# A change to a kernel

A Trainium2 kernel in raw Bass. Each change is traced through the code before it is run; then its result is given, and at the end why.

## The inputs

From the reference program:

~~~python
kernel_name = 'mk_flamingo_gated_d4_seqx_r4_d1a5c8'
~~~

The reference program's inputs, by name, type and shape:

~~~text
x: float32 [2, 1024, 256]
ctx_1024: float32 [2, 64, 256]
fside_BxS2_0: float32 [2, 64]
mask_BxSxS2_ik1: int32 [2, 1024, 64]
g_xattn: float32 [4]
g_ffn: float32 [4]
L0_xattn_Wq: float32 [256, 256]
L0_xattn_Wk: float32 [256, 256]
L0_xattn_Wv: float32 [256, 256]
L0_xattn_Wo: float32 [256, 256]
L0_ffn_Wg: float32 [8, 256]
L0_ffn_W1: float32 [8, 256, 1024]
L0_ffn_b1: float32 [8, 1024]
L0_ffn_W2: float32 [8, 1024, 256]
L0_ffn_b2: float32 [8, 256]
L1_xattn_Wq: float32 [256, 256]
L1_xattn_Wk: float32 [256, 256]
L1_xattn_Wv: float32 [256, 256]
L1_xattn_Wo: float32 [256, 256]
L1_ffn_ln1_w: float32 [256]
L1_ffn_ln2_w: float32 [256]
L1_ffn_Wq: float32 [256, 256]
L1_ffn_bq: float32 [256]
L1_ffn_Wk: float32 [256, 64]
L1_ffn_bk: float32 [64]
L1_ffn_Wv: float32 [256, 64]
L1_ffn_bv: float32 [64]
L1_ffn_qn_w: float32 [16]
L1_ffn_kn_w: float32 [16]
L1_ffn_Wg: float32 [16, 16]
L1_ffn_bg: float32 [16]
L1_ffn_Wo: float32 [256, 256]
L1_ffn_bo: float32 [256]
L1_ffn_Wr: float32 [256, 8]
L1_ffn_br: float32 [8]
L1_ffn_W1: float32 [8, 256, 1024]
L1_ffn_b1: float32 [8, 1024]
L1_ffn_W2: float32 [8, 512, 256]
L1_ffn_b2: float32 [8, 256]
L2_xattn_Wq: float32 [256, 256]
L2_xattn_bq: float32 [256]
L2_xattn_Wk: float32 [256, 256]
L2_xattn_bk: float32 [256]
L2_xattn_Wv: float32 [256, 256]
L2_xattn_bv: float32 [256]
L2_ffn_weight_q: int8 [256, 256]
L2_ffn_weight_scale: float32 [256]
L2_ffn_bias: float32 [256]
L3_xattn_ln_media_w: float32 [256]
L3_xattn_ln_media_b: float32 [256]
L3_xattn_ln_lat_w: float32 [256]
L3_xattn_ln_lat_b: float32 [256]
L3_xattn_Wq: float32 [256, 512]
L3_xattn_Wk: float32 [256, 512]
L3_xattn_Wv: float32 [256, 512]
L3_xattn_Wout: float32 [512, 256]
L3_ffn_gate_w: float32 [16, 256]
L3_ffn_w1: float32 [16, 128, 256]
L3_ffn_w2: float32 [16, 256, 128]
L3_ffn_sfc1: float32 [512, 256]
L3_ffn_sfc2: float32 [512, 256]
L3_ffn_sfc3: float32 [256, 512]
~~~

## The kernel

This version passes the check below. Parts that the changes do not touch are left out, as marked.

~~~python
from contextlib import ExitStack
import numpy as np
import concourse.bass as bass
from concourse import mybir
ALU = mybir.AluOpType
ACT = mybir.ActivationFunctionType
AX = mybir.AxisListType
F32 = mybir.dt.float32
F32R = mybir.dt.float32r
BF16 = mybir.dt.bfloat16
I32 = mybir.dt.int32
U32 = mybir.dt.uint32
I8 = mybir.dt.int8
NT = 16
CAP = 538
NB1, NB3 = 23, 47
RXA = 34 * 128
# ... lines 18 to 20 left out
SML = {}
# ... lines 22 to 37 left out
        self.sem, self.n = sem, 0
def settle(e, own, ins):
    own.n += 1
    ins.then_inc(own.sem, 1)
    e.wait_ge(own.sem, own.n)
# ... lines 43 to 55 left out
def build(nc, d, out):
    with ExitStack() as ctx:
# ... lines 58 to 60 left out
        psum = ctx.enter_context(nc.psum_tensor("psum", [128, 8, 512], F32))
        def sem(name):
            return ctx.enter_context(nc.semaphore(name))
        def sems(name, n):
            return [sem(f"{name}{i}") for i in range(n)]
# ... lines 66 to 68 left out
        xb0, yb0 = dram("xb0", RXA), dram("yb0", 8 * CAP)
        xb1, yb1 = dram("xb1", NB1 * 128), dram("yb1", NB1 * 128)
        xb3, yb3 = dram("xb3", NB3 * 128), dram("yb3", NB3 * 128)
        def view(off, *dims, mem=arena):
            n = int(np.prod(dims))
            v = mem[:, off:off + n]
            if len(dims) == 1:
                return v
            names = "abcdef"[:len(dims)]
            return v.rearrange(f"p ({' '.join(names)}) -> p {' '.join(names)}",
                               **{k: s for k, s in zip(names, dims)})
# ... lines 80 to 82 left out
        XN = view(4096, NT, 256)
        oXT, oAW, oW, oR, oC = 8192, 12288, 16384, 32768, 49152
        XT = view(oXT, 2, 2048)
        oS = oC + NCST
        cst = lambda n: view(oC + CST[n][0], CST[n][1])
        sml = lambda n: view(oS + SML[n][0], SML[n][1])
# ... lines 89 to 105 left out
        xn = lambda t: XN[:, t, :]
# ... lines 107 to 112 left out
        s_x, s_bn, s_rs, s_xn = sem("x_tile"), sem("bn_stats"), sem("rstd"), sem("xn_tile")
        s_tp, s_xt = sem("turned"), sem("xt_cols")
        def mm(e, o, l, r, start, stop):
            return e.matmul(o, l, r, start=start, stop=stop, skip_group_check=True)
# ... lines 117 to 119 left out
        def pool_rstd(e, n, t, eps=1e-5, scale=1.0):
            e.wait_ge(s_bn, n)
            settle(e, pool, e.tensor_scalar(VE[:, t:t + 1], MV[:, t, 1:2], scale, eps, ALU.mult, ALU.add))
            e.tensor_tensor(RS[:, t:t + 1], VE[:, t:t + 1], cst("nhalf")[:, 0:1], ALU.pow).then_inc(s_rs, 1)
        def dve_norm(e, n, t, src=xs):
            e.wait_ge(s_rs, n)
            e.tensor_scalar(xn(t), src(t), MV[:, t, 0:1], RS[:, t:t + 1], ALU.subtract, ALU.mult).then_inc(s_xn, 1)
# ... lines 127 to 133 left out
        def pe_turn(e, r, i, need, src=xn):
            pt = psum[:, 6 + i % 2, :].rearrange("p (t k q) -> p t k q", t=2, k=2)
            e.wait_ge(*need)
            if i >= 2:
                e.wait_ge(s_xt, 8 * r + r // 7 + i - 1)
            for t in range(2):
                for k in range(2):
                    m = e.transpose(pt[:, t, k, :], src(2 * i + t)[:, 128 * k:128 * k + 128], ident)
            m.then_inc(s_tp, 1)
        def act_turn(e, r, i, cols=None):
            pt = psum[:, 6 + i % 2, :].rearrange("p (t k q) -> p t k q", t=2, k=2)
            ov = XT[:, :, 256 * i:256 * i + 256].rearrange("p k (t q) -> p t k q", t=2)
            e.wait_ge(s_tp, 8 * r + r // 7 + i + 1)
            if cols is None:
                e.activation(ov, pt, ACT.Copy).then_inc(s_xt, 1)
            else:
                for k in range(2):
                    m = e.activation(ov[:, :, k, :], pt[:, :, k, :], ACT.Identity, bias=cols[1][:, k:k + 1],
                                     scale=cols[0][:, k:k + 1])
                m.then_inc(s_xt, 1)
# ... lines 154 to 199 left out
        VP = view(oR + 6144, 2, 8, 34)
# ... lines 201 to 205 left out
        ON = view(oXT, 2, 256)
# ... lines 207 to 221 left out
        s_pv, s_on, s_to, s_ot, s_wo = sem("values"), sem("o_normed"), sem("o_turned"), sem("o_kept"), sem("o_prod")
# ... lines 223 to 277 left out
        def dve_heads(e, L):
# ... lines 279 to 294 left out
            for h in range(2):
                for b in range(2):
                    ov = (VP if L else VP0)[64 * h:64 * h + 64, b, :, 16 * h:16 * h + 16]
# ... lines 298 to 304 left out
        def dve_normalise(e, L, t, bank):
# ... lines 306 to 309 left out
            ov = ON[:, t % 2, :].rearrange("p (q h c) -> p q h c", q=8, h=2)
# ... lines 311 to 430 left out
        def pe_xattn(e, L):
            pe_heads(e, L)
            B = 16 * L
            for i in range(NT + 5):
# ... lines 435 to 458 left out
                if 0 <= t < NT:
                    e.wait_ge(s_ea, 16 * (L - 1) + t + 1)
                    e.wait_ge(s_ed, 16 * (L - 1) + t + 1)
                    if t:
                        e.wait_ge(s_on, PVB[L] + t)
# ... lines 464 to 466 left out
        def act_xattn(e, L):
            act_heads(e, L)
            for i in range(NT + 4):
                t = i - 2
                if 0 <= t < NT:
# ... lines 472 to 474 left out
                    e.activation(EV[:, t % 2, 0:4, :], psum[:, 4, :].rearrange("p (q n) -> p q n", q=4),
                                 ACT.Copy).then_inc(s_ea, 1)
# ... lines 477 to 485 left out
        def dve_xattn(e, L):
# ... lines 487 to 490 left out
            for i in range(NT + 5):
# ... lines 492 to 516 left out
                if 0 <= t < NT:
                    dve_normalise(e, L, t, 6)
                    if L == 2:
                        e.wait_ge(s_on, PVB[L] + t + 1)
                        e.scalar_tensor_tensor(out=xs(t), in0=ON[:, t % 2, :], scalar=TG[:, L:L + 1], in1=xs(t),
                                               op0=ALU.mult, op1=ALU.add).then_inc(s_x, 1)
                        dve_next_norm(e, 2 * L + 1, t)
        def pool_xattn(e, L):
            pool_heads(e, L)
            lag = 5 if L == 1 else 3
            for i in range(1, NT + lag):
# ... lines 528 to 532 left out
                t = i - lag
                if 0 <= t < NT:
                    pool_rstd(e, 16 * (2 * L + 1) + t + 1, t)
        s_lg, s_gx, s_ge = sem("logits"), sem("gate_args"), sem("gate_exps")
        s_scan, s_rk, s_tot = sem("scanned"), sem("ranks"), sem("totals")
        s_slot, s_er, s_sct = sem("slots"), sem("block_experts"), sems("scattered", 3)
        s_gth = sems("gathered", 8)
        def pe_logits(e, r, t, PL, w, E):
            e.wait_ge(s_xt, 8 * r + r // 7 + t // 2 + 1)
            for k in range(2):
                m = mm(e, PL[:, t, :], XT[:, k, 128 * t:128 * t + 128], w[:, E * k:E * k + E], k == 0, k == 1)
            if t == NT - 1:
                m.then_inc(s_lg, 1)
        def pe_turn_logits(e, r, need, src, w, E):
            PL = psum[:, 0, 0:NT * E].rearrange("p (t e) -> p t e", t=NT)
            for i in range(9):
                if i < 8:
                    pe_turn(e, r, i, need(i), src)
                if i:
                    pe_logits(e, r, 2 * i - 2, PL, w, E)
                    pe_logits(e, r, 2 * i - 1, PL, w, E)
# ... lines 554 to 601 left out
        def dve_pick(e, OH, add, E, KT, o, dst):
# ... lines 603 to 606 left out
                settle(e, dve, e.tensor_tensor(TMP, TMP, OH, ALU.mult))
            else:
# ... lines 609 to 615 stand in the diff
        def pool_gather(e, buf, idx, col, dst, s):
            e.indirect_dma_start(dst, None, buf, bass.IndirectOffsetOnAxis(idx[:, col:col + 1], 0)).then_inc(s_gth[s], 16)
# ... lines 618 to 623 left out
        f0_IS, f0_IG = view(o + 16328, 32).bitcast(U32), f0_IDF[:, 0, :].bitcast(U32)
        W1P, W2P = rview(oW + 8192, 2, 2, 1024), rview(oW + 12288, 2, 8, 256)
        XP, HP = rview(oXT, 2, 2, CAP + 2), rview(o + 4160, 2, 8, CAP + 2)
        f0_B2, f0_Y = view(oXT + 2160, 2, 256), view(oXT + 2672, 3, 256)
        f0_Xg, f0_HF = view(o + 1600, 2, 5, 256), view(o + 12800, 2, CAP + 2)
# ... lines 629 to 634 left out
        s_f0b = sems("b2_in", 2)
        def raw_w1(x, k):
            return view(oW + 4096 * (x % 2), 2, 1024)[:, k]
        def raw_w2(x, h):
            return view(oW + 4096 * (x % 2) + 2048, 2, 1024)[:, h]
        def parts_w2(h):
            return tuple(w[:, 4 * h:4 * h + 4].rearrange("p f n -> p (f n)") for w in (W2P[:, 0], W2P[:, 1]))
        def act_hi(e, dst, src, sig):
            e.activation(dst, src, ACT.Copy).then_inc(sig, 1)
# ... lines 644 to 736 left out
        def act_ffn0(e):
# ... lines 738 to 749 left out
            for x in range(8):
                for f in range(8):
# ... lines 752 to 755 left out
                    e.activation(hf.rearrange("p (c n) -> p c n", c=2), psum[:, bk:bk + 2, 0:270], ACT.Gelu,
                                 bias=sml("b1c")[:, 8 * x + f:8 * x + f + 1]).then_inc(s_gelu, 1)
                    if f % 2 == 0:
# ... lines 759 to 761 left out
                        e.activation(HP[:, 0, f, :], hf, ACT.Copy).then_inc(s_ha, 1)
# ... lines 763 to 767 left out
        def dve_ffn0(e):
            PL = psum[:, 0, 0:128].rearrange("p (t e) -> p t e", t=NT)
# ... lines 770 to 786 left out
            e.tensor_copy(f0_IG, POS).then_inc(s_slot, 1)
# ... lines 788 to 796 left out
            e.wait_ge(s_slot, 1)
# ... lines 798 to 831 left out
            for t in range(NT):
                for k in range(2):
                    s = (2 * t + k) % 8
                    e.wait_ge(s_gth[s], 16 * (t // 4 + 1))
# ... lines 836 to 839 left out
                m.then_inc(s_x, 1)
                dve_next_norm(e, 2, t)
# ... lines 842 to 848 stand in the diff
            for t in range(NT + 3):
                if t < NT:
                    if t >= 4:
                        e.wait_ge(s_x, 16 + t - 3)
                    for k in range(2):
                        pool_gather(e, yb0, f0_IG, NT * k + t, f0_G[:, (2 * t + k) % 8, :], (2 * t + k) % 8)
                if t >= 3:
                    pool_rstd(e, 32 + t - 2, t - 3)
        def sp_ffn0(e):
            def load_w(x):
                e.wait_ge(s_w1d, 2 * (x - 1))
                e.wait_ge(s_w2d, 2 * (x - 1))
                e.dma_start(view(oW + 4096 * (x % 2), 4096), d["w0"][x]).then_inc(s_w0[x % 2], 16)
            def load_rows(x):
                if x >= 2:
                    e.wait_ge(s_tu, 3 * (x - 1))
                e.dma_start(f0_Xg[:, x % 2, 0:4, :], xb0[CAP * x:CAP * x + 512, :].rearrange(
                    "(a p) n -> p a n", p=128)).then_inc(s_rin[x % 2], 16)
                e.dma_start(f0_Xg[0:26, x % 2, 4, :], xb0[CAP * x + 512:CAP * x + CAP, :]).then_inc(s_rin[x % 2], 16)
# ... lines 868 to 873 left out
            e.wait_ge(s_sct[0], 16 * 32)
# ... lines 875 to 879 left out
            for x in range(8):
# ... lines 881 to 884 left out
                for a in range(5):
                    n = 128 if a < 4 else 26
                    e.wait_ge(s_yd, 5 * x + a + 1)
                    e.dma_start(yb0[CAP * x + 128 * a:CAP * x + 128 * a + n, :], f0_Y[0:n, ny % 3, :]).then_inc(
# ... lines 889 to 893 left out
            e.dma_start(view(oAW, 2048), d["aw"][2]).then_inc(s_aw[0], 16)
# ... lines 895 to 916 left out
        H2 = view(o + 8192, NT, 256)
# ... lines 918 to 921 left out
        f1_Lg, f1_SLOT, f1_SLI = view(f1_w + 256, NT, 8), view(f1_w + 2460, 16), view(f1_w + 2476, 16).bitcast(U32)
# ... lines 923 to 935 left out
        s_bin, s_wm, s_bh = sem("bias_in"), sem("moe_w_in"), sem("bias_parts")
# ... lines 937 to 1204 left out
        def dve_ffn1(e):
# ... lines 1206 to 1306 left out
            for g in range(4):
                for t in range(4 * g, 4 * g + 4):
                    e.wait_ge(s_wo1, t + 1)
                    e.tensor_tensor(xn(t), psum[:, 2 + t % 4, 0:256], xn(t), ALU.add).then_inc(s_xa, 1)
                e.wait_ge(s_rs2, g + 2)
                for t in range(4 * g, 4 * g + 4):
                    e.tensor_scalar(H2[:, t, :], xn(t), RS2[:, t:t + 1], None, ALU.mult).then_inc(s_h2, 1)
# ... lines 1314 to 1319 left out
            PL = psum[:, 0, 0:128].rearrange("p (t e) -> p t e", t=NT)
# ... lines 1321 to 1328 left out
            e.sem_inc(s_slot, 1)
            e.sem_inc(s_er, 1)
            e.wait_ge(s_sct[1], 16 * 16)
# ... lines 1332 to 1344 left out
        def pool_ffn1(e):
            e.wait_ge(s_x, 48)
            settle(e, pool, e.memset(view(o + 10752, 1104), 0.0))
            e.memset(VX[:, :, :, 16:17], 1.0).then_inc(s_vx, 2)
            e.wait_ge(s_xn, 64)
# ... lines 1350 to 1378 left out
            for g in range(4):
                for t in range(4 * g, 4 * g + 4):
                    e.wait_ge(s_xa, t + 1)
                    e.tensor_tensor(xn(t), xn(t), sml("bob"), ALU.add).then_inc(s_xb, 1)
                e.wait_ge(s_sm, 4 * g + 4)
# ... lines 1384 to 1390 stand in the diff
        m_W8, m_WB = view(q0, 128).bitcast(I32), view(q0 + 128, 2, 128).bitcast(BF16)
        m_AMX, m_XSC, m_INV, NMAG = view(q0 + 512, NT), view(q0 + 528, NT), view(q0 + 544, NT), view(q0 + 560, 1)
# ... lines 1393 to 1396 left out
        m_CN = view(oW + 14848, 256)
# ... lines 1398 to 1405 left out
        def sp_mid(e):
            e.wait_ge(s_bu, 2 * NB1)
# ... lines 1408 to 1410 left out
            e.dma_start(view(oW, 4096), d["w3a"]).then_inc(s_w3, 16)
        def dve_combine1(e, t):
            s = t % 8
            e.wait_ge(s_gth[s], 64 + 16 * (t // 8 + 1))
            settle(e, dve, e.tensor_tensor(m_G[:, s, :], m_G[:, s, :], xn(t), ALU.add))
            e.scalar_tensor_tensor(out=xs(t), in0=m_G[:, s, :], scalar=TG[:, 5:6], in1=xs(t), op0=ALU.mult,
                                   op1=ALU.add).then_inc(s_x, 1)
            e.wait_ge(s_x, 48 + t + 1)
            dve_stats(e, t)
        def dve_mid(e):
            e.wait_ge(s_bu, 2 * NB1)
# ... lines 1422 to 1429 left out
            e.tensor_scalar(m_CN, m_CN, MV[:, 15, 0:1], RS[:, 15:16], ALU.subtract, ALU.mult).then_inc(s_xn, 1)
# ... lines 1431 to 1438 left out
            for i in range(NT + 8):
                t = i - 6
                if 0 <= t < NT:
                    e.wait_ge(s_qbi, t + 1)
                    e.tensor_tensor(xs(t), m_V[:, t % 3, :], xs(t), ALU.add).then_inc(s_x, 1)
                    e.wait_ge(s_x, 64 + after8(t))
# ... lines 1445 to 1449 left out
                if 0 <= t < NT:
                    e.wait_ge(s_qm, t + 1)
                    if t >= 3:
                        e.wait_ge(s_x, 64 + after8(t - 3))
# ... lines 1454 to 1456 left out
                if 0 <= t < NT:
                    dve_norm(e, 81 + after2(t), t)
                    e.wait_ge(s_xn, 81 + after2(t))
# ... lines 1460 to 1464 left out
                    e.tensor_scalar(m_Q1[:, t % 3, :], xn(t), m_INV[:, t:t + 1], MAG, ALU.mult, ALU.add).then_inc(s_q1, 1)
                t = i - 3
                if 0 <= t < NT:
# ... lines 1468 to 1471 left out
                    e.tensor_tensor(m_ON[:, t % 2, :].rearrange("p (q h c) -> p q h c", q=8, h=2),
                                    pv[:, :, 0:32].rearrange("p q (h c) -> p q h c", h=2), bc(rc, 3, 16),
                                    ALU.mult).then_inc(s_on, 1)
                    e.wait_ge(s_on, PVB[2] + t + 1)
                    e.scalar_tensor_tensor(out=xs(t), in0=m_ON[:, t % 2, :], scalar=TG[:, 2:3], in1=xs(t), op0=ALU.mult,
                                           op1=ALU.add).then_inc(s_x, 1)
# ... lines 1478 to 1534 left out
        def act_turn6(e, i):
            pt = psum[:, 7, :].rearrange("p (t k q) -> p t k q", t=2, k=2)
            ov = XT[:, :, 256 * i:256 * i + 256].rearrange("p k (t q) -> p t k q", t=2)
# ... lines 1538 to 1542 left out
        def pe_mid(e):
# ... lines 1544 to 1547 left out
            for i in range(NT + 9):
# ... lines 1549 to 1573 left out
                if 0 <= t < NT:
                    e.wait_ge(s_ea, 16 + t + 1)
                    if t:
                        e.wait_ge(s_on, PVB[2] + t)
# ... lines 1578 to 1591 left out
                if i == 17:
                    e.wait_ge(s_w3, 16)
                    e.wait_ge(s_xt, 52)
# ... lines 1595 to 1597 left out
        def act_mid(e):
            act_heads(e, 2)
            e.wait_ge(s_mk, 2)
            for i in range(NT + 9):
                t = i
                if t < NT:
# ... lines 1604 to 1606 left out
                    e.activation(SXA[:, t % 2, :], psum[:, 0:2, :].rearrange("p a n -> p (a n)"), ACT.Copy).then_inc(s_scp, 1)
# ... lines 1608 to 1614 left out
                if 0 <= t < NT:
# ... lines 1616 to 1618 left out
                    e.activation(EV[:, t % 2].rearrange("p q n -> p (q n)"), psum[:, 2:4, :].rearrange("p a n -> p (a n)"),
                                 ACT.Copy).then_inc(s_ea, 1)
                t = i - 4
                if 0 <= t < NT:
# ... lines 1623 to 1629 left out
                    e.activation(m_QTT[:, t % 3].rearrange("p k n -> p (k n)"), psum[:, 5, 0:128].bitcast(BF16),
                                 ACT.Copy).then_inc(s_qk, 1)
# ... lines 1632 to 1635 left out
        x3_WQ, x3_WK, x3_WV = view(oW, 2, 512), view(oW + 1024, 2, 512), view(oW + 2048, 2, 512)
        x3_WO, x3_CN, x3_CT = view(oW + 3072, 4, 256), m_CN, view(oCTX, 2, 128)
        x3_K1, x3_K2 = rview(o, 2, 2, 1088), rview(oW + 4096, 2, 2, 1088)
# ... lines 1639 to 1649 stand in the diff
        def side3(G, j):
            n = G // 2
            if j == 1 and G:
                return ("s", G - 1, 0)
            if j == 2 and G + 2 < 16:
# ... lines 1655 to 1662 stand in the diff
        SIDE3 = FIRST3 + [side3(G, j) for G in range(16) for j in range(9) if side3(G, j)] + [("s", 15, 0), ("o", 15, 0),
# ... lines 1664 to 1670 stand in the diff
        def block3(G):
            return G // 8, G // 2 % 4, G % 2
        def tiles3(G, i):
            t = 8 * (G // 8) + 4 * (G % 2) + 2 * i
            return t, t + 1
        def high3(a):
            return slice(64 * a, 64 * a + 64)
        def keys3(c):
            return slice(512 * c, 512 * c + 512 if c < 2 else 1088)
        def pe_side3(e, s):
            kind, a, c = s
            bk, was = SIDE3_BANK[s], SIDE3_WAS[s]
            if was is not None:
                if was[0] == "o":
                    e.wait_ge(s_x, 96 + tiles3(was[1], was[2])[1] + 1)
                else:
                    if was[0] in "kqm":
# ... lines 1688 to 1693 stand in the diff
            if kind == "k":
                n = 512 if c < 2 else 64
                for k in range(2):
                    m = mm(e, psum[:, bk, 0:n], x3_WK[:, k, 128 * p:128 * p + 128], src[:, k, :], k == 0, k == 1)
            elif kind == "v":
                for x in range(4 if c < 2 else 1):
                    for k in range(2):
                        m = mm(e, psum[0:rows, bk, 128 * x:128 * x + 128], src[:, k, rows * x:rows * x + rows],
                               x3_WV[:, k, 128 * p:128 * p + 128], k == 0, k == 1)
            elif kind == "q":
                b, p, h = block3(a)
                for k in range(2):
                    m = mm(e, psum[:, bk, :], x3_WQ[:, k, 128 * p:128 * p + 128],
                           XT[:, k, 1024 * b + 512 * h:1024 * b + 512 * h + 512], k == 0, k == 1)
            elif kind == "m":
                e.wait_ge(s_mx, 48 + a + 1)
                for t in range(4):
                    m = mm(e, psum[0:65, bk, 128 * t:128 * t + 128], x3_NM[:, t, :], ident, True, True)
            elif kind == "s":
                e.wait_ge(s_pa, 8 * a + 8)
                for x in range(2):
                    m = mm(e, psum[64 * x:64 * x + 64, bk, :], ones[:, 0:64], x3_AC[:, a % 2, x, :], True, True)
            else:
# ... lines 1717 to 1723 stand in the diff
            kind, a, c = s
            if kind == "o":
                return
            bk = SIDE3_BANK[s]
            e.wait_ge(s_mi, SIDE3_AT[s] + 1)
            if kind == "k":
                for x in range(2):
                    e.activation(x3_K1[high3(x), a % 2, x, keys3(c)], psum[high3(x), bk, 0:512 if c < 2 else 64],
                                 ACT.Copy).then_inc(s_mo, 1)
                for x in range(2):
                    e.wait_ge(s_mo, SIDE3_KEPT[s] - 3 + x)
                    e.activation(x3_K1[high3(1 - x), a % 2, x, keys3(c)], x3_K1[high3(x), a % 2, x, keys3(c)],
                                 ACT.Copy).then_inc(s_mo, 1)
            elif kind == "v":
                if c < 2:
                    m = e.activation(x3_VF[:, a % 2, 4 * c:4 * c + 4, :].rearrange("p x n -> p (x n)"), psum[:, bk, :],
                                     ACT.Copy)
                else:
                    m = e.activation(x3_VF[0:64, a % 2, 8, :], psum[0:64, bk, 0:128], ACT.Copy)
                m.then_inc(s_mo, 1)
            elif kind == "q":
                for x in range(2):
                    e.activation(x3_Q1[high3(x), a % 3, x, :], psum[high3(x), bk, :], ACT.Copy).then_inc(s_mo, 1)
                for x in range(2):
                    e.wait_ge(s_mo, SIDE3_KEPT[s] - 3 + x)
                    e.activation(x3_Q2[high3(x), a % 3, x, :], x3_Q1[high3(x), a % 3, x, :], ACT.Copy).then_inc(s_mo, 1)
            elif kind == "m":
# ... lines 1751 to 1757 stand in the diff
            bk = SIDE3_BANK[s]
            if kind in "kq":
                for x in range(2):
                    r = high3(x)
                    e.wait_ge(s_mo, SIDE3_KEPT[s] - 3 + x)
# ... lines 1763 to 1771 left out
            elif kind == "o":
                e.wait_ge(s_mi, SIDE3_AT[s] + 1)
                for y, t in enumerate(tiles3(a, c)):
                    e.scalar_tensor_tensor(out=xs(t), in0=psum[:, bk, 256 * y:256 * y + 256], scalar=TG[:, 3:4], in1=xs(t),
                                           op0=ALU.mult, op1=ALU.add).then_inc(s_x, 1)
                for t in tiles3(a, c):
                    e.wait_ge(s_x, 96 + t + 1)
# ... lines 1779 to 1788 left out
        def pe_rough3(e, G, i):
            n, (bk, at) = G // 2, rough3(G, i)
            if at % 17 == 0:
                e.wait_ge(s_lo3, SIDE3_LOW["q", G, 0])
                e.wait_ge(s_mo, SIDE3_KEPT["k", n, 1 if G == 0 else 2])
# ... lines 1794 to 1799 left out
            if i == 0:
                if G == 0:
                    e.wait_ge(s_mo, SIDE3_KEPT["k", 0, 2])
# ... lines 1803 to 1826 left out
        def pe_scores3(e, G, j):
# ... lines 1828 to 1833 left out
            if j == 0:
                e.wait_ge(s_mo, SIDE3_KEPT["m", G, 0])
                e.wait_ge(s_lo3, SIDE3_LOW["m", G, 0])
            for a in range(2):
                r = slice(0, 65 if a == 0 else 128)
                m = mm(e, psum[0:rows, 2 * (g % 2) + a, :], x3_K2[r, n % 2, a, kt], x3_Q2[r, G % 3, a, :], False, True)
            m.then_inc(s_sc, 1)
        def pe_values3(e, G, j):
            n, g, rows = G // 2, 9 * G + j, 128 if j < 8 else 64
            e.wait_ge(s_ex, 48 + g + 1)
            if j == 0 and G:
                e.wait_ge(s_oc, G)
# ... lines 1846 to 1856 left out
            e.activation(x3_P[0:rows, g % 4].rearrange("p a n -> p (a n)"),
                         psum[0:rows, bk:bk + 2, :].rearrange("p a n -> p (a n)"), ACT.Exp, scale=0.125).then_inc(s_ex, 1)
# ... lines 1859 to 1876 stand in the diff
            e.wait_ge(s_ex, 48 + g + 1)
            if j == 1:
# ... lines 1879 to 1885 left out
        def sp_xattn3(e):
            e.wait_ge(s_xt, 57)
# ... lines 1888 to 1894 stand in the diff
            for k in range(2):
                m = e.transpose(psum[:, 5, 128 * k:128 * k + 128], x3_CN[:, 128 * k:128 * k + 128], ident)
            m.then_inc(s_tp, 1)
            e.wait_ge(s_xt, 57)
            pe_side3(e, FIRST3[6])
            pe_side3(e, FIRST3[7])
            for r in rough_order3(0):
                pe_rough3(e, 0, r)
            pe_side3(e, FIRST3[8])
            e.wait_ge(s_mo, SIDE3_KEPT[FIRST3[7]])
            e.wait_ge(s_lo3, SIDE3_LOW[FIRST3[7]])
            e.wait_ge(s_one, 1)
            for G in range(16):
                for j in range(9):
# ... lines 1909 to 1915 left out
                    if side3(G, j):
                        pe_side3(e, side3(G, j))
# ... lines 1918 to 1927 stand in the diff
                m = e.activation(x3_CT[:, k, :], psum[:, 5, 128 * k:128 * k + 128], ACT.Identity,
                                 bias=sml("mbc")[:, k:k + 1], scale=sml("mwc")[:, k:k + 1])
            m.then_inc(s_xt, 1)
            for s in FIRST3[6:]:
                act_side3(e, s)
            for G in range(16):
                for j in range(9):
                    act_weigh3(e, G, j)
                    if j == 1 and G:
# ... lines 1937 to 1944 stand in the diff
            for i, r in enumerate(rough_order3(0)):
                dve_rough3(e, 0, r)
# ... lines 1947 to 1950 left out
            for G in range(16):
                for j in range(9):
# ... lines 1953 to 1956 left out
                    if side3(G, j):
                        dve_side3(e, side3(G, j))
# ... lines 1959 to 1968 stand in the diff
            e.wait_ge(s_x, 96)
            e.wait_ge(s_xt, 57)
# ... lines 1971 to 1973 left out
                settle(e, pool, e.tensor_copy(x3_K2[0:1, n, 1, :], bc(ones[0:1, 0], 1, 1088)))
# ... lines 1975 to 1987 stand in the diff
        f3_HS = view(o, 4, 2048)
        f3_w = o + 8192
        f3_Lg, f3_W12 = view(f3_w + 3200, NT, 16), view(f3_w + 3456, 2, NT)
        f3_GW = view(oT + 378, 16)
        f3_SLOT, f3_SLI = view(f3_w + 3488, 32), view(f3_w + 3520, 32).bitcast(U32)
        f3_S1 = view(f3_w + 3600, 2, 512)
        f3_q = f3_w + 4624
        f3_XG, f3_XGT, f3_H = view(f3_q, 4, 256), view(f3_q + 1024, 3, 2, 128), view(f3_q + 1792, 2, 128)
        f3_HTT, f3_Y, f3_SGM = view(f3_q + 2048, 2, 128), view(f3_q + 2304, 3, 256), view(f3_q + 3072, 2, 128)
        f3_G = view(oW + 4096, 8, 256)
        s_sg, s_hs = sem("shared_gate"), sem("shared_h")
        RIN3, ROUT3 = (320, 304, 0, 0), (416, 384, 208)
        def sp_ffn3(e):
            def load(j):
                if j >= 4:
                    e.wait_ge(s_bt, 23 + j - 3)
                e.dma_start(f3_XG[:, j % 4, :], xb3[128 * j:128 * j + 128, :]).then_inc(s_rin[j % 4], 16)
            e.wait_ge(s_sct[2], 16 * 32)
            for j in range(4):
                load(j)
            for j in range(NB3 + 2):
                if j + 4 < NB3:
# ... lines 2010 to 2014 left out
        def pe_shared(e, c):
            for f in range(4):
                n = 4 * c + f
                b1 = 2 * (n % 2) + 2
                e.wait_ge(s_xt, 57 + 2 * c + 2)
# ... lines 2020 to 2039 left out
        def dve_shared(e, c):
# ... lines 2041 to 2047 left out
            for t in range(4 * c, 4 * c + 4):
                e.wait_ge(s_dn, 40 + t + 1)
# ... lines 2050 to 2056 stand in the diff
            e.wait_ge(s_er, 2)
            for c in range(2):
# ... lines 2059 to 2066 left out
            def up(j):
# ... lines 2068 to 2071 left out
                for k in range(2):
                    m = mm(e, psum[:, 2 + j % 2, 0:128], f3_XGT[:, j % 3, k, :],
                           f3_W1[:, bass.ds(regs[j], 1), k, :].rearrange("p e n -> p (e n)"), k == 0, k == 1)
# ... lines 2075 to 2080 left out
            def down(j):
                e.wait_ge(s_ba, 23 + j + 1)
                e.wait_ge(s_bo, 23 + j - 1) if j >= 2 else e.wait_ge(s_yd, 48)
                mm(e, psum[:, 6 + j % 2, 0:256], f3_HTT[:, j % 2, :],
                   f3_W2[:, bass.ds(regs[j], 1), :].rearrange("p e n -> p (e n)"), True, True).then_inc(s_bd, 1)
            regs = {}
# ... lines 2087 to 2093 stand in the diff
                if j + 2 < NB3:
                    turn(j + 2)
                if 1 <= j <= NB3:
# ... lines 2097 to 2099 left out
            e.wait_ge(s_bh_, 23 + NB3)
            e.wait_ge(s_ba, 23 + NB3)
            e.wait_ge(s_bo, 23 + NB3)
# ... lines 2103 to 2110 stand in the diff
                act_shared(e, c)
            def keep(j):
# ... lines 2113 to 2115 left out
                e.activation(f3_XGT[:, j % 3, :, :].rearrange("p k n -> p (k n)"), psum[:, j % 2, 0:256],
                             ACT.Copy).then_inc(s_bx, 1)
            keep(0)
            keep(1)
            for j in range(NB3 + 2):
                if j < NB3:
# ... lines 2122 to 2125 left out
                if j + 2 < NB3:
                    keep(j + 2)
                if j >= 2:
# ... lines 2129 to 2131 left out
                        e.wait_ge(s_rout[y % 3], ROUT3[y % 3] + 16 * (y // 3))
                    e.activation(f3_Y[:, y % 3, :], psum[:, 6 + y % 2, 0:256], ACT.Copy).then_inc(s_bo, 1)
# ... lines 2134 to 2145 stand in the diff
            e.wait_ge(s_ge, 3)
            settle(e, dve, e.tensor_scalar(f3_W12[:, 0, :], f3_GW, 1.0, None, ALU.add))
            settle(e, dve, e.reciprocal(f3_W12[:, 0, :], f3_W12[:, 0, :]))
            settle(e, dve, e.tensor_scalar(f3_W12[:, 0, :], f3_W12[:, 0, :], TG[:, 7:8], None, ALU.mult))
            e.tensor_tensor(f3_W12[:, 1, :], f3_W12[:, 0, :], f3_GW, ALU.mult)
            V1 = dve_blocks(e, 2, 16, NB3, f3_w)
            e.sem_inc(s_er, 1)
            e.wait_ge(s_rk, 3)
            dve_pick(e, OH, V1, 16, 32, f3_w, f3_SLOT)
            settle(e, dve, e.tensor_copy(f3_SLI, f3_SLOT))
            e.sem_inc(s_slot, 1)
            for c in range(2):
                dve_shared(e, c)
            for j in range(NB3 + 1):
                if j < NB3:
# ... lines 2161 to 2171 left out
            for c in range(2):
                dve_shared(e, 2 + c)
                for t in range(8 * c, 8 * c + 8):
                    e.wait_ge(s_yd, 40 + t + 1)
                    for k in range(2):
                        s = (2 * t + k) % 8
                        e.wait_ge(s_gth[s], 96 + 16 * (t // 4 + 1))
                        m = e.scalar_tensor_tensor(out=xs(t), in0=f3_G[:, s, :], scalar=f3_W12[:, k, t:t + 1], in1=xs(t),
                                                   op0=ALU.mult, op1=ALU.add)
                        if k == 0:
                            settle(e, dve, m)
                    m.then_inc(s_fx, 1)
# ... lines 2184 to 2190 stand in the diff
                e.wait_ge(s_rout[s], ROUT3[s] + 16 * len(range(s, NB3, 3)))
            for t in range(NT):
# ... lines 2193 to 2198 stand in the diff
            for t in range(NT):
                if STAGES == 8:
                    e.wait_ge(s_fx, t + 1)
                else:
                    e.wait_ge(s_x, 16 * (STAGES - 1) + t + 1)
# ... lines 2204 to 2390 left out
~~~

## The check

Each version is built for the chip and then run in the instruction-level simulator with its race detector on. The run must end, and the outputs must be finite and agree with the reference within bounds. A version can fail by a data race, a semaphore race, a deadlock, NaN or inf, wrong values, a read of memory that it has not written, or a refusal by the build. The simulator fills memory that was never written with NaN and refuses most reads of bytes that still belong to an earlier tile. The race detector takes semaphore waits and drains, with what follows from them, as order. Queue order serves between TensorE's matmuls and transposes, except in the row-tile case below; on another engine it does not order a compute instruction's write after an earlier compute instruction's read, whatever the distance. It also counts as data races, when nothing orders them, two engines on one PSUM bank and 32-partition quadrant, reads included; two matmuls from different row tiles of one tiling mode into one bank and quadrant; and two Pool instructions in which different Q7 cores both read or both write the same 16 partitions, the cores being counted from each operand's start partition. A wait on an engine's compute instruction covers its earlier compute instructions. Most reads of SBUF or PSUM bytes last written under another tensor's name are refused, padding included.

## Change 1, to the kernel above

~~~diff
--- before.py
+++ after.py
@@ -609,7 +609,7 @@
                 settle(e, dve, e.tensor_tensor(TMP, R, OH, ALU.mult))
             settle(e, dve, e.tensor_reduce(dst, TMP.rearrange("p e k -> p k e"), AX.X, ALU.add))
         def pool_scatter(e, n, buf, src, idx, cols, bound):
-            for c in range(cols):
+            for c in cols:
                 e.indirect_dma_start(
                     buf, bass.IndirectOffsetOnAxis(idx[:, c:c + 1], 0), src(c % NT), None,
                     bounds_check=bound, oob_is_err=False).then_inc(s_sct[n], 16)
@@ -842,7 +842,7 @@
         def pool_ffn0(e):
             e.wait_ge(s_slot, 1)
             e.wait_ge(s_zero, N_ZERO)
-            pool_scatter(e, 0, xb0, xn, f0_IS, 32, 8 * CAP - 1)
+            pool_scatter(e, 0, xb0, xn, f0_IS, range(32), 8 * CAP - 1)
             for s in range(3):
                 e.wait_ge(s_rout[s], 16 * len(range(s, 40, 3)))
             e.wait_ge(s_dn, 40)
@@ -1384,7 +1384,7 @@
                 rstd2(slice(4 * g, 4 * g + 4), 1.0 / 256)
             e.wait_ge(s_slot, 2)
             e.wait_ge(s_h2, NT)
-            pool_scatter(e, 1, xb1, lambda t: H2[:, t, :], f1_SLI, 16, NB1 * 128 - 1)
+            pool_scatter(e, 1, xb1, lambda t: H2[:, t, :], f1_SLI, range(16), NB1 * 128 - 1)
         q0 = oW + 8192
         m_G, m_AM = view(oW + 4096, 8, 256), view(oW + 6144, 512).bitcast(BF16).rearrange("p (t l) -> p t l", t=NT)
         m_MI, m_ON = view(oW + 6656, 1024).bitcast(I32), view(oW + 7680, 2, 256)
@@ -1639,11 +1639,13 @@
         x3_Q1, x3_Q2 = rview(o + 4352, 3, 2, 512), rview(oAW, 3, 2, 512)
         x3_VF, x3_P, x3_AC = view(o + 7424, 2, 9, 128), view(o + 9728, 4, 2, 512), view(o + 13824, 2, 2, 512)
         x3_MX, x3_M1, x3_NM = view(o + 15872, 4, 2, 3), view(o + 15896, 4, 2), view(o + 15904, 4, 65)
-        x3_SM, x3_RC, x3_OE = view(oAW + 3072, 512), view(oAW + 3584, 512), view(4096, 4, 1024)
+        x3_SM, x3_RC = view(oAW + 3072, 512), view(oAW + 3584, 512)
+        x3_OE = [view(oW + 8448 + 1024 * p, 1024) for p in range(3)] + [view(oW + 15360, 1024)]
         s_mi, s_mo, s_lo3 = sem("side_made"), sem("side_kept"), sem("low_parts")
         s_one = sem("ones_rows")
         s_am, s_ar = sem("rough_scores"), sem("rough_maxima")
         s_pa, s_oc = sem("keys_summed"), sem("values_kept")
+        s_rc3 = sem("divisors_made")
         FIRST3 = [("k", 0, 0), ("k", 0, 1), ("q", 0, 0), ("v", 0, 0), ("v", 0, 1), ("q", 1, 0), ("k", 0, 2), ("v", 0, 2),
                   ("m", 0, 0)]
         FIRST_BANK3 = (0, 1, 2, 3, 0, 1, 7, 4, 7)
@@ -1655,8 +1657,8 @@
                 return ("q", G + 2, 0)
             if 3 <= j <= 5 and n + 1 < 8:
                 return ("v" if G % 2 else "k", n + 1, j - 3)
-            if 6 <= j <= 7 and G >= 7 and (G - 1) // 2 % 4 == 3:
-                return ("o", G - 1, j - 6)
+            if 6 <= j <= 7 and G in (8, 9, 15):
+                return ("o", G - 1 if G == 15 else G - 2, j - 6)
             if j == 8 and G + 1 < 16:
                 return ("m", G + 1, 0)
             return None
@@ -1664,7 +1666,7 @@
                                                                                                ("o", 15, 1)]
         SIDE3_AT = {s: i for i, s in enumerate(SIDE3)}
         SIDE3_BANK = {s: FIRST_BANK3[i] if i < 9 else 7 for i, s in enumerate(SIDE3)}
-        SIDE3_BANK["o", 15, 1] = 5
+        SIDE3_BANK["o", 15, 0], SIDE3_BANK["o", 15, 1] = 0, 1
         SIDE3_WAS = {s: next((x for x in SIDE3[:i][::-1] if SIDE3_BANK[x] == SIDE3_BANK[s]), None) for i, s in enumerate(SIDE3)}
         SIDE3_KEPT = {s: sum({"k": 4, "q": 4, "o": 0}.get(x[0], 1) for x in SIDE3[:i + 1]) for i, s in enumerate(SIDE3)}
         SIDE3_LOW = {s: sum({"k": 2, "q": 2, "m": 1}.get(x[0], 0) for x in SIDE3[:i + 1]) for i, s in enumerate(SIDE3)}
@@ -1688,6 +1690,8 @@
                         e.wait_ge(s_lo3, SIDE3_LOW[was])
                     if was[0] in "vms":
                         e.wait_ge(s_mo, SIDE3_KEPT[was])
+            if s == ("o", 14, 0):
+                e.wait_ge(s_xt, 61)
             if kind in "kv":
                 b, p, rows = a // 4, a % 4, 128 if c < 2 else 64
                 src = XT[:, :, 1024 * b + 512 * c:1024 * b + 512 * c + 512] if c < 2 else x3_CT[:, :, 64 * b:64 * b + 64]
@@ -1717,7 +1721,7 @@
                 e.wait_ge(s_on, 40 + a + 1 + (c if a == 15 else 0))
                 for y, t in enumerate(tiles3(a, c)):
                     for p in range(4):
-                        m = mm(e, psum[:, bk, 256 * y:256 * y + 256], x3_OE[:, p, 128 * (t % 8):128 * (t % 8) + 128],
+                        m = mm(e, psum[:, bk, 256 * y:256 * y + 256], x3_OE[p][:, 128 * (t % 8):128 * (t % 8) + 128],
                                x3_WO[:, p, :], p == 0, p == 3)
             m.then_inc(s_mi, 1)
         def act_side3(e, s):
@@ -1751,7 +1755,7 @@
                 e.activation(x3_Q2[0:64, a % 3, 1, :], psum[0:64, bk, :], ACT.Copy).then_inc(s_mo, 1)
             else:
                 if a:
-                    e.wait_ge(s_on, 40 + a)
+                    e.wait_ge(s_rc3, 4 * a)
                 e.activation(x3_SM, psum[:, bk, :], ACT.Copy).then_inc(s_mo, 1)
         def dve_side3(e, s):
             kind, a, c = s
@@ -1859,18 +1863,31 @@
         def act_values3(e, G):
             b, p, h = block3(G)
             e.wait_ge(s_pv, 40 + 9 * G + 9)
-            e.activation(x3_OE[:, p, 512 * h:512 * h + 512], psum[:, 4, :], ACT.Copy).then_inc(s_oc, 1)
-        def dve_divide3(e, G, i):
-            b, p, h = block3(G)
+            e.activation(x3_OE[p][:, 512 * h:512 * h + 512], psum[:, 4, :], ACT.Copy).then_inc(s_oc, 1)
+        def quarters3(G, j):
+            if G == 15:
+                return [0, 1] if j == 2 else [2] if j == 3 else [3] if j == 4 else []
+            if G % 2:
+                return [j - 3] if 3 <= j <= 6 else []
+            return [0] if j == 5 else [1, 2] if j == 6 else [3] if j == 7 else []
+        def dve_divisors3(e, G, i):
             if i == 0:
                 e.wait_ge(s_mo, SIDE3_KEPT["s", G, 0])
-            m = e.reciprocal(x3_RC[:, 128 * i:128 * i + 128], x3_SM[:, 128 * i:128 * i + 128])
-            if i == 3 or (G, i) == (15, 1):
-                c = slice(0, 512) if G < 15 else slice(128 * i - 128, 128 * i + 128)
-                settle(e, dve, m)
-                e.wait_ge(s_oc, G + 1)
-                ov = x3_OE[:, p, 512 * h + c.start:512 * h + c.stop]
-                e.tensor_tensor(ov, ov, x3_RC[:, c], ALU.mult).then_inc(s_on, 1)
+                if G:
+                    e.wait_ge(s_on, 40 + G)
+            e.reciprocal(x3_RC[:, 128 * i:128 * i + 128], x3_SM[:, 128 * i:128 * i + 128]).then_inc(s_rc3, 1)
+        def pool_divide3(e, G):
+            b, p, h = block3(G)
+            e.wait_ge(s_rc3, 4 * G + 4)
+            e.wait_ge(s_oc, G + 1)
+            ov = x3_OE[p][:, 512 * h:512 * h + 512]
+            e.tensor_tensor(ov, ov, x3_RC, ALU.mult).then_inc(s_on, 1)
+        def dve_divide3(e, G, c):
+            b, p, h = block3(G)
+            e.wait_ge(s_rc3, 4 * G + c.stop // 128)
+            e.wait_ge(s_oc, G + 1)
+            ov = x3_OE[p][:, 512 * h + c.start:512 * h + c.stop]
+            e.tensor_tensor(ov, ov, x3_RC[:, c], ALU.mult).then_inc(s_on, 1)
         def pool_sum3(e, G, j):
             g, rows = 9 * G + j, 128 if j < 8 else 64
             ac = x3_AC[0:rows, G % 2]
@@ -1888,7 +1905,18 @@
             e.wait_ge(s_x, 96)
             e.dma_start(view(oW + 12288, 3072), d["w3b"][:, 8192:8192 + 3072]).then_inc(s_w3, 16)
             e.wait_ge(s_sc, 48 + 144)
-            e.dma_start(view(oW + 4096, 8192), d["w3b"][:, 0:8192]).then_inc(s_wm, 16)
+            e.dma_start(view(oW + 4096, 4096), d["w3b"][:, 0:4096]).then_inc(s_wm, 16)
+            e.wait_ge(s_x, 112)
+            e.dma_start(view(oW + 8192, 4096), d["w3b"][:, 4096:8192]).then_inc(s_wm, 16)
+        PL3 = psum[:, 5, 0:256].rearrange("p (t e) -> p t e", t=NT)
+        def pe_next3(e, i):
+            if i in (1, 5):
+                e.wait_ge(s_mo, SIDE3_KEPT["s", 14 if i == 1 else 15, 0])
+            if i < 8:
+                pe_turn(e, 7, i, (s_xn, 113 + 2 * i + 2))
+            if i:
+                pe_logits(e, 7, 2 * i - 2, PL3, sml("wg3"), 16)
+                pe_logits(e, 7, 2 * i - 1, PL3, sml("wg3"), 16)
         def pe_xattn3(e):
             e.wait_ge(s_xn, 65)
             e.wait_ge(s_x, 96)
@@ -1918,10 +1946,17 @@
                     if j < 8 and G + 1 < 16:
                         for i in rough_step3(j):
                             pe_rough3(e, G + 1, i)
+                    if G == 15 and 2 <= j <= 5:
+                        pe_next3(e, j - 2)
             pe_values3(e, 15, 7)
             pe_values3(e, 15, 8)
-            for s in SIDE3[-3:]:
-                pe_side3(e, s)
+            pe_next3(e, 4)
+            pe_side3(e, SIDE3[-3])
+            pe_next3(e, 5)
+            pe_side3(e, SIDE3[-2])
+            pe_side3(e, SIDE3[-1])
+            for i in range(6, 9):
+                pe_next3(e, i)
         def act_xattn3(e):
             e.wait_ge(s_tp, 57)
             for k in range(2):
@@ -1937,8 +1972,13 @@
                         act_values3(e, G - 1)
                     if side3(G, j):
                         act_side3(e, side3(G, j))
+                    if G == 15 and 2 <= j <= 5:
+                        act_turn(e, 7, j - 2)
             act_values3(e, 15)
+            act_turn(e, 7, 4)
             act_side3(e, SIDE3[-3])
+            for i in range(5, 8):
+                act_turn(e, 7, i)
         def dve_xattn3(e):
             e.wait_ge(s_x, 96)
             e.memset(x3_NM, 0.0)
@@ -1959,10 +1999,19 @@
                     if j < 8 and G + 1 < 16:
                         for i in rough_step3(j):
                             dve_rough3(e, G + 1, i)
-                    if 2 <= j <= 5 and G:
-                        dve_divide3(e, G - 1, j - 2)
-            for i in range(4):
-                dve_divide3(e, 15, i)
+                    if G:
+                        for i in quarters3(G, j):
+                            dve_divisors3(e, G - 1, i)
+                    if (G, j) == (15, 4):
+                        dve_divide3(e, 14, slice(0, 512))
+                    if G in (9, 11) and 2 <= j <= 5:
+                        dve_norm(e, 113 + 2 * (G - 9) + j - 1, 2 * (G - 9) + j - 2)
+            for t in range(8, 12):
+                dve_norm(e, 113 + t + 1, t)
+            for i in range(2):
+                dve_divisors3(e, 15, 2 * i)
+                dve_divisors3(e, 15, 2 * i + 1)
+                dve_divide3(e, 15, slice(256 * i, 256 * i + 256))
             for s in SIDE3[-2:]:
                 dve_side3(e, s)
         def pool_xattn3(e):
@@ -1975,13 +2024,18 @@
             e.sem_inc(s_one, 1)
             for G in range(16):
                 for j in range(1, 9):
+                    if (G, j) == (15, 8):
+                        for t in tiles3(14, 0):
+                            pool_rstd(e, 113 + t + 1, t)
                     pool_sum3(e, G, j)
-                if G in (7, 8, 15):
+                    if 1 <= G < 15 and j == 7:
+                        pool_divide3(e, G - 1)
+                if G in (8, 9):
                     for i in range(2):
-                        for t in tiles3(G - 1, i):
+                        for t in tiles3(G - 2, i):
                             pool_rstd(e, 113 + t + 1, t)
-            for i in range(2):
-                for t in tiles3(15, i):
+            for a, i in ((14, 1), (15, 0), (15, 1)):
+                for t in tiles3(a, i):
                     pool_rstd(e, 113 + t + 1, t)
         f3_W1, f3_W2 = view(oW + 4096, 16, 2, 128), view(oW + 8192, 16, 256)
         f3_F1, f3_F2, f3_F3 = view(oW + 12288, 2, 512), view(oW + 13312, 2, 512), view(oW + 14336, 4, 256)
@@ -2050,7 +2104,6 @@
                 e.scalar_tensor_tensor(out=xs(t), in0=psum[:, 6 + t % 2, 0:256], scalar=TG[:, 7:8], in1=xs(t), op0=ALU.mult,
                                        op1=ALU.add).then_inc(s_yd, 1)
         def pe_ffn3(e):
-            pe_turn_logits(e, 7, lambda i: (s_xn, 113 + 2 * i + 2), xn, sml("wg3"), 16)
             pe_ranks(e, 3, 16, 32, f3_w)
             pe_totals(e, 16, 32, f3_w)
             e.wait_ge(s_w3, 32)
@@ -2087,7 +2140,7 @@
             e.wait_ge(s_hs, 8)
             turn(0)
             turn(1)
-            e.wait_ge(s_wm, 192)
+            e.wait_ge(s_wm, 208)
             for j in range(NB3 + 2):
                 if j < NB3:
                     up(j)
@@ -2103,8 +2156,6 @@
             for c in range(2, 4):
                 pe_shared(e, c)
         def act_ffn3(e):
-            for i in range(8):
-                act_turn(e, 7, i)
             e.wait_ge(s_gx, 3)
             e.activation(f3_GW, f3_GW, ACT.Exp).then_inc(s_ge, 1)
             for c in range(2):
@@ -2134,12 +2185,10 @@
             for c in range(2, 4):
                 act_shared(e, c)
         def dve_ffn3(e):
-            e.wait_ge(s_x, 112)
-            for t in range(NT):
+            for t in range(12, NT):
                 dve_norm(e, 113 + t + 1, t)
-            PL = psum[:, 0, 0:256].rearrange("p (t e) -> p t e", t=NT)
             e.wait_ge(s_lg, 3)
-            settle(e, dve, e.tensor_copy(f3_Lg, PL))
+            settle(e, dve, e.tensor_copy(f3_Lg, PL3))
             OH, M_, MI = dve_top(e, f3_Lg, 16, 2, f3_w)
             e.tensor_tensor(f3_GW, M_[:, 1, :], M_[:, 0, :], ALU.subtract).then_inc(s_gx, 1)
             dve_scan(e, OH, 16, 32, f3_w)
@@ -2184,7 +2233,10 @@
         def pool_ffn3(e):
             e.wait_ge(s_slot, 3)
             e.wait_ge(s_xn, 113 + NT)
-            pool_scatter(e, 2, xb3, xn, f3_SLI, 32, NB3 * 128 - 1)
+            for c in range(32):
+                if c >= 4:
+                    e.wait_ge(s_sct[2], 16 * (c - 3))
+                pool_scatter(e, 2, xb3, xn, f3_SLI, [c], NB3 * 128 - 1)
             e.wait_ge(s_bu, 46 + NB3)
             e.wait_ge(s_bd, 23 + NB3)
             for s in range(3):
@@ -2193,6 +2245,9 @@
                 if t >= 4:
                     e.wait_ge(s_fx, t - 3)
                 for k in range(2):
+                    n = 2 * t + k - 4
+                    if n >= 0:
+                        e.wait_ge(s_gth[n % 8], 96 + 16 * (n // 8 + 1))
                     pool_gather(e, yb3, f3_SLI, NT * k + t, f3_G[:, (2 * t + k) % 8, :], (2 * t + k) % 8)
         s_out = sem("out")
         def sp_end(e):
~~~

### Trace

1. Hunks in order.
- `pool_scatter` takes an iterable of columns; calls 0 and 1 pass `range(32)`, `range(16)`.
- `x3_OE` leaves 4096..8192 (XN) for four 1024-word pieces in oW; new `s_rc3`.
- `side3` moves the "o" items; ("o",15,0/1) use banks 0 and 1; ("o",14,0) waits on `s_xt` 61.
- The divide splits into DVE reciprocals and Pool/DVE multiplies; `x3_SM` is guarded by `s_rc3`.
- The `w3b` load splits in two on `s_wm`.
- `pe_next3` and `act_turn` put round 7's transposes and logits (bank 5) inside xattn3; norms and rstd move too.
- ffn3 drops those parts and waits on `s_wm` 208; its scatters and gathers gain waits.

2. Scatter calls 0 and 1: `for c in cols` gives the same 32 and 16 columns. Nothing changes.

3. Space of `x3_OE`. `x3_K2` is oW+4096 plus 4352, ending at oW+8448. Pieces are 8448..9472, 9472..10496, 10496..11520 and 15360..16384. The first `w3b` load covers 12288..15360, so it meets none. Act writes each 512-column half before any multiply. Where `oCTX` lies is left out.

4. Do OE halves get overwritten early? ("o",6) reads columns 0..511 at G=8, j=6,7; `act_values3(8)` writes piece 0, columns 0..511, at G=9, j=1, after `s_pv` 40+81, an increment of later PE work. ("o",7) reads 512..1023 at G=9; `act_values3(9)` comes at G=10. Ordered.

5. `s_on`: Pool divides 0..13 (G=1..14) bring 41..54. DVE `dve_divisors3(14,0)` waits for 54, then `dve_divide3(14)` makes 55, and the halves of 15 make 56 and 57. ("o",15,c) wants 56+c. ("o",6) wants 47, made at Pool (7,7), before PE (8,6). The two engines' increments are ordered by the wait on 54.

6. `x3_RC` and `x3_SM`: divisors of G, quarter 0, wait `s_on` 40+G, so the previous multiply has read RC. Act's copy of SM for a waits `s_rc3` 4a, all four quarters of a-1. At G=15 `quarters3` gives 0,1 then 2 then 3 for block 14, and the multiply waits for 60. The final halves wait 62 and 64. Closed. Pool's multiply has only SBUF operands, which Pool can access.

7. Could Pool deadlock? At (8,7) it waits for `s_rc3` 32, from DVE (8,7), which needs PE's ("o",6,1), which needs `s_on` 47, already made at Pool (7,7). At (15,8) it waits `s_bn` 122 from ("o",14,0); PE needs `s_xt` 61 from Act (15,5). Nothing there needs Pool's sum (15,8).

8. Order of tiles: `tiles3` gives 6: 0..3, 7: 4..7, 14: 8..11, 15: 12..15. Pool rstd runs 0..15 with `s_rs` 114..129. DVE norms at G=9 are t=0..3 (n=114..117), at G=11 t=4..7 (118..121), then 8..11, then 12..15 in ffn3. Counts agree, and XN no longer holds OE.

9. Banks for `pe_next3`. i=0 uses bank 6 at (15,2); the roughs of 15 ended in G=14, and "m",15 waited `s_mx` 64. i=1 uses bank 7 and waits for "s",14 kept. i=2 and 3 wait `s_xt` 58 and 59, the copies out of turns 0 and 1. ("o",14,0) returns to bank 7 after 61, turn 3's copy. i=5 waits for "s",15. Logits in bank 5 each complete before the next `start`, so a cleared has-written bit loses nothing.

10. ("o",15,0/1) in banks 0 and 1: scores g=142 used those; `pe_values3(15,7)` waited `s_ex` 48+143, so Act's read is done. g=143 used 2 and 3. Closed.

11. Tail order: PE next(4), "s",15, next(5), "o",15; Act values(15), turn 4, "s",15, turns 5..7; DVE norms 8..11, divisors, "o",15, then norms 12..15 in ffn3. next(6) wants `s_xn` 127, norms of 12 and 13, which follow "o",15 on DVE. No cycle.

12. XT is overwritten by turns 0..3 at G=15; its last readers, q for 15 and k/v of block 7, were PE work in G≤13, before the transposes whose `s_tp` Act awaits. Closed.

13. `s_wm`: first load after `s_sc` 192 fills 4096..8191; the second after `s_x` 112 fills 8192..12287, after the last OE reads. 192-16+32=208, a full total. f3_F3 ends at oW+15360. Closed.

14. Gathers: earlier counts are 4·16 plus 2·16 = 96 per semaphore. n=2t+k-4 waits 96+16·(n//8+1) on `s_gth[n%8]`. Trip t=2,k=0: n=0, 112 on slot 0, with one gather in flight. Last, t=15,k=1: n=27, slot 3, 160. The next gather on that slot follows this wait, so one increment source meets each wait.

15. Scatters: `if c >= 4: e.wait_ge(s_sct[2], 16 * (c - 3))`, each raising `s_sct[2]` by 16. Could different increments meet the wait? At c=4, scatters 0,1,2,3 are issued with no wait among them, and the wait asks 16. Any one of the four, or a mix of their per-engine +1s, reaches 16. At c=17 the threshold is 224 with up to 272 issued; scatters 13..16 may be open, so again which completions count is undetermined. At c=31 it is 448 with 496 issued. The Trainium skill's DMA page says that DMAs are not ordered through one queue, and that in-flight transfers sharing a semaphore can satisfy an intermediate count early; it asks for one semaphore per in-flight slot.

16. Does something order those completions? Between the issues stand only these same waits; the indirect DMAs share the Pool queue, and the skill grants no completion order there. Scatters 0 and 1 are awaited only at their full totals (512, 256), and gathers use eight semaphores. No data depends on the partial wait, since `sp_ffn3` waits for 512, but the semaphore check concerns the wait itself.

17. Weighing: the moved buffers, banks and counts hold in the printed lines. The remaining fault is the partial wait on `s_sct[2]`, present on every schedule from c=4 on. The forecast is a semaphore race; a pass remains possible if the detector takes one queue's DMA increments as ordered.

Verdict before the run: it fails with a semaphore race (chance of passing: 36 in 100).

### Result

The version failed with a semaphore race.

~~~text
SemaphoreRace: Pool (I-22820) waits for semaphore $161 scattered2 >= 16, which can be met by Pool (I-22808) (incremented it to 16) and also by Pool (I-22817) (incremented it to 64): on hardware the wait may pass after either.
~~~

## Trying a fix

Step 15 found this: `scattered2 >= 16` is the wait at c=4; Pool (I-22808), reaching 16, is scatter 0, and Pool (I-22817), reaching 64, is scatter 3. Each wait must ask for every increment issued so far. The gathers' waits in step 14 already do.

~~~diff
--- before.py
+++ after.py
@@ -2235,6 +2235,6 @@
             e.wait_ge(s_xn, 113 + NT)
             for c in range(32):
-                if c >= 4:
-                    e.wait_ge(s_sct[2], 16 * (c - 3))
+                if c and c % 4 == 0:
+                    e.wait_ge(s_sct[2], 16 * c)
                 pool_scatter(e, 2, xb3, xn, f3_SLI, [c], NB3 * 128 - 1)
             e.wait_ge(s_bu, 46 + NB3)
~~~

At c = 4, 8, ..., 28 the wait asks 16 * c, exactly the increments of the c scatters issued; later ones are ordered after it. At most four scatters stay in flight, and `sp_ffn3` still meets 512. No semaphore, buffer or total changes, and Pool waits only for issued transfers, so no cycle arises. The remaining risk is a second fault hidden by the first, in the moved banks or the gathers that follow. Chance of passing: 84 in 100.

The patched version passed the check.

The pass confirms that full-count waits close the race; it was not run on a chip. "Each wait must ask for every increment issued so far" is too strong: one semaphore per in-flight slot would also do. The patch orders more than that needs: it gives up the change's sliding window, since scatter 4 now waits for scatters 0 to 3, not for scatter 0 alone. No other printed place needs mending.

## Why change 1 failed

The Trainium skill's DMA page gives the rule that decides: DMA completions are not ordered, so in-flight transfers sharing a semaphore can satisfy an intermediate count early, and it asks for one semaphore per in-flight slot; a wait for all that was issued, as in the patch, also passes the check. Before the change `s_sct[2]` was also raised 32 times, but its printed wait, in `sp_ffn3`, was the full `16 * 32`, which no subset can meet.

On a chip the wait could pass early, but it only limits scatters in flight; the reader of `xb3` still waits for all 512. By the code only the checker objects (not run).

The trace in hindsight. The forecast was right. Step 15 decided it, and step 16 closed the escape through queue order. The result settles the doubt left in step 17, whether the detector takes one Pool queue's DMA increments as ordered: it does not. Step 3 left the place of `oCTX` open because its line is left out. The patched version changes only the scatter wait in `pool_ffn3`, so its pass shows that the check finds no fault in the moved buffers, the bank 5 logits, the split `w3b` load and the gather waits.

To carry over. When a change adds a throttle on DMAs already in flight, compare each wait's threshold with the increments issued by then on that semaphore. If a partial count can be met by more than one open transfer, give each in-flight slot its own semaphore, or wait for the full count issued and accept that the window drains.
